# A change to a kernel

A Trainium2 kernel in raw Bass. Each change is traced through the code before it is run; then its result is given, and at the end why.

## The inputs

From the reference program:

~~~python
kernel_name = 'mk_decoder_postln_d1_seqx_r4_ecc4c3'
~~~

The reference program's inputs, by name, type and shape:

~~~text
x: float32 [32, 256, 256]
ctx_1024: float32 [32, 120, 256]
fside_1xSxS2_0: float32 [1, 256, 120]
L0_attn_Wq: float32 [256, 256]
L0_attn_Wk: float32 [16, 256]
L0_attn_Wv: float32 [16, 256]
L0_xattn_W1: float32 [256, 256]
L0_xattn_b1: float32 [256]
L0_xattn_W2: float32 [256, 256]
L0_xattn_b2: float32 [256]
L0_ffn_Wg: float32 [8, 256]
L0_ffn_W1: float32 [8, 1024, 256]
L0_ffn_b1: float32 [8, 1024]
L0_ffn_Wo: float32 [256, 512]
L0_ffn_bo: float32 [256]
~~~

## The kernel

This version passes the check below. Parts that the changes do not touch are left out, as marked.

~~~python
from contextlib import ExitStack
import numpy as np
import concourse.bass as bass
from concourse import mybir
F32 = mybir.dt.float32
BF16 = mybir.dt.bfloat16
F32R = mybir.dt.float32r
U32 = mybir.dt.uint32
ALU = mybir.AluOpType
ACT = mybir.ActivationFunctionType
AX = mybir.AxisListType
P = 128
# ... lines 13 to 15 left out
KROWS = 96
MROWS = 3
class Step:
    def __init__(self, j, r):
        self.j, self.r = j, r
    def back(self, k):
        return Step(self.j, self.r - k)
    @property
    def fixed(self):
# ... lines 25 to 37 left out
def attention(nc, ctx, io, dram):
    B, S, D = io["x"].shape
    SC = io["context"].shape[1]
    NH = 16
    DK = D // NH
    DC = D // P
    QC = S // P
    E = io["wg_t"].shape[1]
    UNITS = 16
    SELF_SCALE = DK ** -0.5
    CROSS_SCALE = D ** -0.5
    GROUP = 4 * SC
    NGROUP = B // 4
    STRIDE = dram["stride"]
    def sb(name, shape, dt=F32):
        return ctx.enter_context(nc.sbuf_tensor(name, shape, dt))
    def ps(name, shape, dt=F32):
# ... lines 55 to 60 stand in the diff
    neg_one = sb("neg_one", [P, QC])
    eps_c = sb("eps_c", [P, QC])
    one_c = sb("one_c", [P, 1])
    wq = sb("wq", [P, DC, D])
    wk = sb("wk", [P, DC, KROWS])
    wv = sb("wv", [P, DC, DK])
    wg = sb("wg", [P, DC, E])
# ... lines 68 to 99 stand in the diff
    xres = sb("xres", [P, 2, QC, D])
    y1 = sb("y1", [P, 2, QC, D])
# ... lines 102 to 137 left out
    before = sb("before", [P, P], BF16)
# ... lines 139 to 143 left out
    base = dram["base"]
    psS = ps("psS", [P, 2, 512])
    psT = ps("psT", [P, 2, 512])
    psO = ps("psO", [P, 2, 512])
# ... lines 148 to 154 stand in the diff
        "dispatched0", "dispatched1",
        "q_projected", "kv_projected", "max_scored", "m_transposed", "scored", "pv_done", "att_transposed",
        "x1_transposed", "cross_scored", "cprob_transposed", "cross_out", "x2_transposed", "gate_scored", "counted",
        "q1_cast", "kv_cast", "k_mid", "m_copied", "exp_done", "att_copied", "x1t_copied", "cross_exp",
# ... lines 159 to 164 left out
    sm = {n: sem(n) for n in names}
    def wait(eng, name, value):
        if isinstance(value, int) and value <= 0:
            return
        eng.wait_ge(sm[name], value)
# ... lines 170 to 172 left out
    def active(b):
        return not b.fixed or 0 <= b.n < B
    def clamp(b):
        return Step(0, B - 1) if b.fixed and b.n >= B else b
    def pipeline(eng, step):
        for r in range(8):
            step(Step(0, r))
        with eng.Fori(2, B // 4) as j:
            for r in range(4):
# ... lines 182 to 208 stand in the diff
                sp.dma_start(xt[:, b.s2], io["x_t"][bass.ds(b.n, 1)].rearrange("o (c p) s -> p (o c) s", p=P)
# ... lines 210 to 215 stand in the diff
                sp.dma_start(dram["sum"][0:B * S, :].rearrange("(b s) d -> b s d", s=S)[bass.ds(b.n, 1)].rearrange("o (c p) d -> p (o c) d", p=P), x2[:, b.s2, :, 0:D]
                             ).then_inc(sm[f"x2_stored{b.s2}"], 16)
            b = t.back(3)
            if active(b):
                wait(sp, "y1_ready", done(b.back(2)))
                sp.dma_start(xres[:, b.s2], io["x"][bass.ds(b.n, 1)].rearrange("o (c p) d -> p (o c) d", p=P)
# ... lines 222 to 228 left out
            if active(b):
                wait(sp, "m_copied", done(b))
                sp.dma_start(qstack[KROWS:KROWS + MROWS, b.s4], mrows[:, b.s2]).then_inc(sm[f"m_stacked{b.s2}"], 16)
            b = t
            if active(b):
                wait(sp, "q1_cast", done(b))
                wait(sp, "q_split", done(b, 2))
                sp.dma_start(dram["q"][b.s2].rearrange("t (c p) s -> p t c s", p=P), qpart[:, b.s2]
                             ).then_inc(sm["q_stored"], 16)
                wait(sp, "q_stored", done(b, 16))
                wait(sp, "scored", done(b.back(4), UNITS))
                for i, part in enumerate(QPART):
# ... lines 241 to 246 stand in the diff
    @block.gpsimd
    def _(pool):
# ... lines 249 to 271 left out
        pool.tensor_copy(ident_b[:, :], ident[:, :]).then_inc(sm["consts_made"], 1)
# ... lines 273 to 280 left out
        def step(t):
            b7, b6, b4 = t.back(7), t.back(6), t.back(4)
            if active(b6):
                wait(pool, "slots_ready", done(b7))
                rstd(b6, "var2_ready", mv2, vare2, nmean2, rstd2, shift2, "rstd2_ready")
            if active(b7):
                if not active(b6):
                    wait(pool, "slots_ready", done(b7))
                for c in range(QC):
                    for k in range(2):
                        pool.indirect_dma_start(
                            out=dram["lists"], out_offset=bass.IndirectOffsetOnAxis(
                                ap=slots[:, b7.s2, 2 * c + k:2 * c + k + 1], axis=0),
                            in_=x2[:, b7.s2, c, :], in_offset=None).then_inc(sm[f"dispatched{b7.s2}"], 16)
            b = t
            if active(b):
                wait(pool, "q_rest", done(b))
                wait(pool, "q_stored", done(b.back(2), 16))
                pool.tensor_tensor(qpart[:, b.s2, 1], qrest[:, b.s2], one_c[:, :].unsqueeze(2).to_broadcast([P, DC, S]),
                                   ALU.mult).then_inc(sm["q_split"], 1)
                wait(pool, "q_split", 2 * b.n + 1)
                pool.tensor_tensor(qpart[:, b.s2, 2], qrest[:, b.s2], qpart[:, b.s2, 1], ALU.subtract
                                   ).then_inc(sm["q_split"], 1)
            if active(b4):
                wait(pool, "att_normed", done(b4, 2))
                wait(pool, f"xres_loaded{b4.s2}", 16 * b4.half + 16)
                pool.tensor_tensor(y1[:, b4.s2], att[:, b4.s2], xres[:, b4.s2], ALU.add).then_inc(sm["y1_ready"], 1)
                rstd(b4, "var1_ready", mv1, vare1, nmean1, rstd1, shift1, "rstd1_ready")
        pipeline(pool, step)
        for s in range(2):
            pool.wait_ge(sm[f"dispatched{s}"], 2 * QC * 16 * (B // 2))
# ... lines 312 to 353 stand in the diff
        bank_b = {"q_projected": ("q_rest", 0, 1, 1), "x2_transposed": ("x2t_copied", 6, 1, 1),
                  "gate_scored": ("gate_link", 6, 7, 1), "kv_projected": ("k_rest", 0, 1, 1),
                  "cprob_transposed": ("cprobt_copied", 5, 1, 1), "counted": ("slot_link", 6, 3, 1)}
        def bank_read(bank, t, use):
            order = list(bank)
            i = order.index(use)
            for k in range(len(order)) if t.fixed else ((i - 1) % len(order),):
# ... lines 361 to 374 left out
        def pv(b, w):
            g, kc = w // 2, w % 2
            wait(pe, "exp_done", UNITS * b.n + 4 * w + 4)
            if kc == 0:
                wait(pe, "att_copied", 2 * b.n + g - 1)
            for i in range(4):
                last = mm(psO[32 * i:32 * i + 32, g, :], vaug[:, b.s4, kc, :], probs[:, (4 * w + i) % PT, :],
                          start=kc == 0, stop=kc == 1)
            last.then_inc(sm["pv_done"], 1)
# ... lines 384 to 389 stand in the diff
                    wait(pe, "x1_ready", done(b5))
                    bank_read(bank_a, t, "x1_transposed")
                    for c in range(QC):
                        for k in range(DC):
                            last = nc.tensor.transpose(psA[:, k * S + c * P:k * S + (c + 1) * P],
# ... lines 395 to 422 left out
                if u == 6 and active(b2):
                    wait(pe, "m_split", done(b2))
# ... lines 425 to 473 left out
                if active(b1):
                    if u == 0:
                        wait(pe, f"q_stacked{b1.s2}", 6 * 16 * (b1.half + 1))
                        wait(pe, "k_split", done(b1))
                    wait(pe, "max_reduced", UNITS * b1.n + u - 1)
# ... lines 479 to 484 left out
                if active(b3):
# ... lines 486 to 488 left out
                    wait(pe, "exp_done", UNITS * b3.n + u - 1)
                    heads = qstack[0:KROWS + MROWS, b3.s4, 8 * g + i:8 * g + i + 5:4, :]
                    mm(psT[:, u % 2, :], kstack[0:KROWS + MROWS, b3.s4, kc * P:(kc + 1) * P], heads,
# ... lines 492 to 516 stand in the diff
                last = nc.scalar.activation(x[:, b.s2, c, 0:D], y[:, b.s2, c, :], ACT.Identity,
                                            scale=rs[:, b.s2, c:c + 1], bias=shift[:, b.s2, c:c + 1])
            last.then_inc(sm[name], 1)
        def copy_att(b, g):
            wait(act, "pv_done", 4 * b.n + 2 * g + 2)
            wait(act, "att_transposed", 2 * b.n + g - 1)
            copy(att_t[:, g, :], psO[:, g, :]).then_inc(sm["att_copied"], 1)
# ... lines 524 to 529 stand in the diff
                    norm(x1, rstd1, shift1, y1, b5, "rstd1_ready", "x1_ready")
                if u == 2 and active(b4):
                    copy_att(b4, 1)
                if u == 2 and active(b5):
                    wait(act, "x1_transposed", done(b5))
                    wait(act, "cross_scored", done(b5.back(2)))
                    copy(x1t[:, b5.s2].rearrange("p c s -> p (c s)"), psA[:, :]).then_inc(sm["x1t_copied"], 1)
                if u == 3 and active(t):
                    wait(act, "q_projected", done(t))
                    wait(act, "q_stored", done(t.back(2), 16))
                    copy(qpart[:, t.s2, 0].rearrange("p c s -> p (c s)"), psB[:, :]).then_inc(sm["q1_cast"], 1)
# ... lines 541 to 545 left out
                if u == 6 and active(b6):
                    wait(act, "x2_transposed", done(b6))
                    wait(act, "gate_scored", done(b6.back(2)))
                    copy(x2t[:, b6.s2].rearrange("p c s -> p (c s)"), psB[:, :]).then_inc(sm["x2t_copied"], 1)
                if u == 7 and active(b2):
                    wait(act, "m_transposed", done(b2))
                    wait(act, f"m_stacked{b2.s2}", 16 * b2.half)
                    copy(mrows[:, b2.s2], psA[0:MROWS * NH * QC, 0:P // 2].bitcast(BF16)).then_inc(sm["m_copied"], 1)
# ... lines 554 to 562 left out
                if u == 10 and active(t):
                    wait(act, "kv_projected", done(t))
                    wait(act, "pv_done", 4 * (t.n - 3))
                    wait(act, "scored", UNITS * (t.n - 3))
                    copy(vaug[:, t.s4, :, 0:DK], psB[:, S:S + QC * DK].rearrange("p (c d) -> p c d", c=QC))
                    copy(kstack[0:KROWS, t.s4], psB[0:KROWS, 0:S]).then_inc(sm["kv_cast"], 1)
# ... lines 569 to 577 left out
                if u == 12 and active(t):
                    wait(act, "k_rest", done(t))
                    copy(kstack[32:64, t.s4], krest[32:64, t.s2])
                    copy(ksmall[64:80, t.s2], krest[64:80, t.s2]).then_inc(sm["k_mid"], 1)
                if u == 13 and active(b5):
                    wait(act, "cprob_transposed", done(b5))
                    wait(act, "cross_out", done(b5.back(2)))
                    copy(cprob_t[:, b5.s2], psB[0:SC, 0:S]).then_inc(sm["cprobt_copied"], 1)
                if active(b3):
                    wait(act, "scored", UNITS * b3.n + u + 1)
                    if u % 4 == 0:
                        wait(act, "pv_done", 4 * b3.n + u // 4 - 1)
                    nc.scalar.activation(probs[:, u % PT, :], psT[:, u % 2, :], ACT.Exp, scale=SELF_SCALE
# ... lines 591 to 610 stand in the diff
        def stats(y, out, b, name):
# ... lines 612 to 620 left out
        def att_reciprocal(b, g):
            view, rec = att_view(b, g)
            wait(dve, "att_transposed", 2 * b.n + g + 1)
            v.reciprocal(rec, view[:, :, :, DK]).then_inc(sm["den_ready"], 1)
# ... lines 625 to 631 left out
        def split_max(b, k):
            m, r, part = negmax[:, b.s2], mrest[:, b.s2], mpart[:, b.s2]
            if k == 0:
                wait(dve, "max_reduced", UNITS * (b.n + 1))
                wait(dve, "m_transposed", done(b.back(2)))
                v.tensor_copy(part[:, 0], m).then_inc(sm["m_link"], 1)
                return
            wait(dve, "m_link", 3 * b.n + k)
            if k == 1:
                v.tensor_tensor(r, m, part[:, 0], ALU.subtract).then_inc(sm["m_link"], 1)
            elif k == 2:
                v.tensor_copy(part[:, 1], r).then_inc(sm["m_link"], 1)
            else:
                v.tensor_tensor(part[:, 2], r, part[:, 1], ALU.subtract).then_inc(sm["m_split"], 1)
        def step(t):
# ... lines 647 to 652 stand in the diff
                    wait(dve, "gate_max", done(b6))
                if u == 13 and active(b4):
                    wait(dve, "stats1_ready", done(b4))
                if active(b1):
                    wait(dve, "max_scored", UNITS * b1.n + u + 1)
                    c, hp = u // 8, u % 8
                    v.tensor_reduce(negmax[:, b1.s2, 2 * hp:2 * hp + 2, c],
                                    psS[:, u % 2, :].rearrange("p (h k) -> p h k", h=2), AX.X, ALU.max, negate=True
# ... lines 661 to 671 left out
                if u == 1 and active(b7):
                    wait(dve, "slot_link", 3 * b7.n + 2)
                    v.tensor_reduce(slotf[:, b7.s2], chosen[:, b7.s2], AX.X, ALU.add).then_inc(sm["slot_link"], 1)
# ... lines 675 to 686 left out
                if u == 4 and active(b5):
                    wait(dve, "cross_scored", done(b5))
                    wait(dve, "cross_exp", done(b5.back(2)))
                    v.scalar_tensor_tensor(cscore[:, b5.s2], psA[:, 0:QC * SC].rearrange("p (c k) -> p c k", c=QC),
                                           CROSS_SCALE, mask[:, :, :], ALU.mult, ALU.add).then_inc(sm["score_link"], 1)
# ... lines 692 to 739 left out
                if u == 12 and active(b6):
                    wait(dve, "gate_exp", done(b6))
                    v.scalar_tensor_tensor(gden[:, b6.s2], gsum[:, b6.s2], GATE_EPS, gtop[:, b6.s2, :, 0], ALU.mult,
                                           ALU.add).then_inc(sm["gate_link"], 1)
# ... lines 744 to 759 left out
                if u == 14 and active(b5):
                    wait(dve, "crec_ready", done(b5))
                    wait(dve, "cross_out", done(b5))
                    for c in range(QC):
# ... lines 764 to 769 stand in the diff
                for c in range(QC):
# ... lines 771 to 773 left out
                if not b6.fixed or b6.n >= 2:
                    v.tensor_scalar(x2[:, b6.s2, :, D + E], x2[:, b6.s2, :, D + E], float(2 * S), None, ALU.add)
# ... lines 776 to 780 left out
                v.tensor_tensor(then, count[:, QC, :], now, ALU.add).then_inc(sm["slot_link"], 1)
        pipeline(dve, step)
def experts(nc, ctx, io, dram):
    base = dram["base"]
    T, D = dram["sum"].shape
    T -= P
    E, _, H2 = io["f1_t"].shape
    H = H2 // 2
    DC, HC = D // P, H // P
    ROW = D + E + 1
    STRIDE = dram["stride"]
    TILES = 2 * T // P + E
    def sb(name, shape, dt=F32):
        return ctx.enter_context(nc.sbuf_tensor(name, shape, dt))
    def ps(name, shape, dt=F32):
# ... lines 796 to 807 stand in the diff
    upto = sb("upto", [P, E])
# ... lines 809 to 815 left out
    exp_tab = sb("exp_tab", [P, TILES], I32)
    pad_place = sb("pad_place", [P, E])
# ... lines 818 to 824 stand in the diff
    g = sb("g", [P, 2, H])
# ... lines 826 to 830 left out
    gt_hi = sb("gt_hi", [P, 2, HC * P], F32R)
    gt_lo = sb("gt_lo", [P, 2, HC * P], F32R)
# ... lines 833 to 835 left out
    psG = ps("psG", [P, 512])
# ... lines 837 to 843 stand in the diff
             "xet_rounded", "xet_split", "sig_ready", "gt_rounded", "gt_split",
             "hb_ready", "ha_ready", "g_ready", "yb_ready", "y_ready", "token_ready", "summed"]
    sm = {n: ctx.enter_context(nc.semaphore(n)) for n in names}
    def wait(eng, name, value):
        if isinstance(value, int) and value <= 0:
            return
        eng.wait_ge(sm[name], value)
    def done(i, per=1):
        return per * (i.n + 1)
    def active(i):
        return not i.fixed or 0 <= i.n < TILES
    def pipeline(eng, step):
        for r in range(8):
            step(Step(0, r))
        with eng.Fori(2, TILES // 4) as j:
            for r in range(4):
# ... lines 860 to 879 stand in the diff
        def step(t):
            if active(t):
                wait(sp, "y_ready", done(t.back(4)))
                row = sp.value_load(row_tab[0:1, bass.ds(t.n, 1)], min_val=0, max_val=E * STRIDE)
                sp.dma_start(xe[:, t.s4], dram["lists"][bass.ds(row, P), :]).then_inc(sm[f"xe_loaded{t.s4}"], 16)
        pipeline(sp, step)
    @block.gpsimd
    def _(pool):
        pool.memset(ident[:, :], 0.0)
        pool.memset(pad[:, :], 0.0).then_inc(sm["consts_made2"], 1)
# ... lines 890 to 893 left out
        pool.wait_ge(sm["consts_made2"], 1)
        pool.affine_select(out=ident[:, :], in_=ident[:, :], compare_op=ALU.not_equal, fill=1.0, base=0,
                           pattern=[[-1, P]], channel_multiplier=1)
        pool.iota(pad[:, ROW - 1:ROW], pattern=[[0, 1]], base=T, channel_multiplier=1,
                  allow_small_or_imprecise_dtypes=True).then_inc(sm["consts_made2"], 1)
        pool.wait_ge(sm["consts_made2"], 2)
        pool.dma_start(dram["lists"][E * STRIDE:E * STRIDE + P, :], pad[:, :]).then_inc(sm["pads_written"], 16)
        pool.dma_start(dram["sum"][T:T + P, :], pad[:, 0:D]).then_inc(sm["pads_written"], 16)
        pool.wait_ge(sm["pad_rows_ready"], 1)
# ... lines 903 to 908 stand in the diff
                wait(pool, "y_ready", done(o))
                wait(pool, "summed", 16 * o.n)
                wait(pool, "yb_ready", done(i))
                pool.tensor_tensor(y[:, i.s2], yb[:, i.s2], weight[:, i.s4].to_broadcast([P, D]), ALU.mult
                                   ).then_inc(sm["y_ready"], 1)
            if active(o):
                if o.fixed and not active(i):
                    wait(pool, "y_ready", done(o))
                    wait(pool, "summed", 16 * o.n)
                pool.indirect_dma_start(out=dram["sum"], out_offset=bass.IndirectOffsetOnAxis(
                    ap=token[:, o.s4:o.s4 + 1], axis=0), in_=y[:, o.s2], in_offset=None, compute_op=ALU.add
                    ).then_inc(sm["summed"], 16)
        pipeline(pool, step)
        pool.wait_ge(sm["summed"], 16 * TILES)
    @block.tensor
    def _(pe):
# ... lines 925 to 931 stand in the diff
                part = slice(k * P, (k + 1) * P)
                mm(out, hi[:, part], w_hi[:, k, columns], start=k == 0, stop=False)
                mm(out, hi[:, part], w_lo[:, k, columns], start=False, stop=False)
            lo_ready()
# ... lines 936 to 942 stand in the diff
                wait(pe, "xet_split", done(i.back(1)))
                for k in range(DC):
                    last = nc.tensor.transpose(psX[:, k * P:(k + 1) * P], xe[:, i.s4, k * P:(k + 1) * P], ident[:, :])
# ... lines 946 to 952 stand in the diff
                        lambda: wait(pe, "xet_split", done(i))).then_inc(sm["b_product"], 1)
            o = t.back(2)
            if active(o):
                wait(pe, "g_ready", done(o))
                wait(pe, "gt_split", done(o.back(1)))
                for k in range(HC):
                    last = nc.tensor.transpose(psG[:, k * P:(k + 1) * P], g[:, o.s2, k * P:(k + 1) * P], ident[:, :])
                last.then_inc(sm["g_transposed"], 1)
            if active(i):
# ... lines 962 to 967 stand in the diff
                product(psY[:, o.s2, 0:D], gt_hi[:, o.s2], gt_lo[:, o.s2], wo_hi, wo_lo, HC, slice(0, D),
                        lambda: wait(pe, "gt_split", done(o))).then_inc(sm["y_product"], 1)
        pipeline(pe, step)
    @block.scalar
    def _(act):
        copy = nc.scalar.copy
# ... lines 974 to 981 stand in the diff
                wait(act, "x_transposed", done(i))
                wait(act, "a_product", done(i.back(2)))
                copy(xet_hi[:, i.s2], psX[:, 0:D]).then_inc(sm["xet_rounded"], 1)
            o = t.back(2)
            if active(o):
                wait(act, "g_transposed", done(o))
                wait(act, "y_product", done(o.back(2)))
                copy(gt_hi[:, o.s2], psG[:, :]).then_inc(sm["gt_rounded"], 1)
            i = t.back(1)
            if active(i):
                wait(act, "hb_ready", done(i))
                wait(act, "g_ready", done(i.back(2)))
                nc.scalar.activation(sig[:, i.s2], hb[:, i.s2], ACT.Sigmoid).then_inc(sm["sig_ready"], 1)
        pipeline(act, step)
    @block.vector
    def _(dve):
        v = nc.vector
        links = 0
        def link(ins):
            nonlocal links
            links += 1
            ins.then_inc(sm["table_link"], 1)
            dve.wait_ge(sm["table_link"], links)
        dve.wait_ge(sm["consts_made2"], 2)
        last = base[:, 0, :]
        link(v.tensor_scalar(pad_place[:, :], last, partition[:, :], None, ALU.add))
        v.tensor_copy(pad_rows[:, :], pad_place[:, :]).then_inc(sm["pad_rows_ready"], 1)
# ... lines 1009 to 1018 left out
        for e in range(E):
            link(v.tensor_scalar(past[:, :], number[:, :], upto[:, e:e + 1], None, ALU.is_ge))
            link(v.scalar_tensor_tensor(rowf[:, :], past[:, :], skip[:, e:e + 1], rowf[:, :], ALU.mult, ALU.add))
            link(v.tensor_tensor(expf[:, :], expf[:, :], past[:, :], ALU.add))
        v.tensor_scalar(row_tab[:, :], rowf[:, :], float(E * STRIDE), None, ALU.min).then_inc(sm["tables_ready"], 1)
        v.tensor_scalar(exp_tab[:, :], expf[:, :], float(E - 1), None, ALU.min).then_inc(sm["tables_ready"], 1)
        dve.wait_ge(sm["tables_ready"], 2)
        dve.wait_ge(sm["wo_rounded"], 1)
# ... lines 1027 to 1039 stand in the diff
                wait(dve, "xet_rounded", done(x))
                v.tensor_tensor(xet_lo[:, x.s2], psX[:, 0:D], xet_hi[:, x.s2].bitcast(F32), ALU.subtract
                                ).then_inc(sm["xet_split"], 1)
            if active(i):
                e = dve.value_load(exp_tab[0:1, bass.ds(i.n, 1)], min_val=0, max_val=E - 1)
# ... lines 1045 to 1051 left out
                v.tensor_copy(weight[:, i.s4], xe[:, i.s4, bass.ds(e + D, 1)]).then_inc(sm["token_ready"], 1)
# ... lines 1053 to 1064 left out
            if active(o):
                wait(dve, "y_product", done(o))
                wait(dve, "y_ready", done(o.back(2)))
                v.tensor_tensor(yb[:, o.s2], psY[:, o.s2, 0:D], bo[:, :], ALU.add).then_inc(sm["yb_ready"], 1)
        pipeline(dve, step)
def final_norm(nc, ctx, io, dram):
    T, D = dram["sum"].shape
    T -= P
    QC = 4
    B = T // (P * QC)
    def sb(name, shape, dt=F32):
        return ctx.enter_context(nc.sbuf_tensor(name, shape, dt))
# ... lines 1077 to 1086 left out
    sm = {n: ctx.enter_context(nc.semaphore(n)) for n in names}
    def wait(eng, name, value):
        if isinstance(value, int) and value <= 0:
            return
        eng.wait_ge(sm[name], value)
    def active(b):
        return not b.fixed or 0 <= b.n < B
# ... lines 1094 to 1105 left out
    def _(sp):
        def step(t):
            if active(t):
                wait(sp, "normed", t.n - 3)
                sp.dma_start(total[:, t.s4], rows[bass.ds(t.n, 1)].rearrange("o p c d -> (o p) c d")
                             ).then_inc(sm[f"total_loaded{t.s4}"], 16)
        pipeline(sp, step)
    @block.scalar
    def _(act):
        def step(t):
            b = t.back(2)
            if active(b):
                wait(act, "normed", b.n + 1)
                act.dma_start(out[bass.ds(b.n, 1)].rearrange("o p c d -> (o p) c d"), result[:, b.s4]
                              ).then_inc(sm[f"result_stored{b.s4}"], 16)
        pipeline(act, step)
        for s in range(4):
            act.wait_ge(sm[f"result_stored{s}"], 16 * (B // 4))
    @block.gpsimd
    def _(pool):
# ... lines 1126 to 1128 left out
        def step(t):
            b = t.back(1)
            if active(b):
                wait(pool, "var3_ready", b.n + 1)
                pool.tensor_tensor(vare[:, b.s4], mv[:, b.s4, :, 1], eps_c[:, :], ALU.add).then_inc(sm["rstd3_ready"], 1)
                wait(pool, "rstd3_ready", 2 * b.n + 1)
                pool.tensor_tensor(rstd[:, b.s4], vare[:, b.s4], neg_half[:, :], ALU.pow).then_inc(sm["rstd3_ready"], 1)
        pipeline(pool, step)
    @block.vector
    def _(dve):
        v = nc.vector
        def step(t):
            if active(t):
                wait(dve, f"total_loaded{t.s4}", 16 * (t.j + t.r // 4) + 16)
                for c in range(QC):
                    last = v.bn_stats(stats[:, t.s4, c, :], total[:, t.s4, c, :])
                last.then_inc(sm["stats3_ready"], 1)
                wait(dve, "stats3_ready", t.n + 1)
            b = t.back(2)
            if active(b):
                wait(dve, "rstd3_ready", 2 * b.n + 2)
                wait(dve, f"result_stored{b.s4}", 16 * (b.j + b.r // 4))
                for c in range(QC):
                    last = v.tensor_scalar(result[:, b.s4, c, :], total[:, b.s4, c, :], mv[:, b.s4, c, 0:1],
                                           rstd[:, b.s4, c:c + 1], ALU.subtract, ALU.mult)
                last.then_inc(sm["normed"], 1)
            if active(t):
                for c in range(QC):
                    last = v.bn_aggr(mv[:, t.s4, c, :], stats[:, t.s4, c, :])
                last.then_inc(sm["var3_ready"], 1)
        pipeline(dve, step)
# ... lines 1160 to 1165 stand in the diff
        dram = {
            "q": nc.dram_tensor("q_parts", (2, 3, D, S), BF16, kind="Internal").ap(),
# ... lines 1168 to 1176 stand in the diff
def kernel(**inputs):
    from concourse import bacc
    from concourse.bass_utils import run_bass_kernel_spmd
    a = {k: np.asarray(v) for k, v in inputs.items()}
    D = a["x"].shape[2]
# ... lines 1182 to 1201 left out
    arrays, io = {}, {}
    for name, array in laid.items():
        array = np.ascontiguousarray(array)
        arrays[f"in_{name}"] = array
        io[name] = nc.dram_tensor(f"in_{name}", array.shape, mybir.dt.from_np(array.dtype), kind="ExternalInput").ap()
# ... lines 1207 to 1210 left out
~~~

## The check

Each version is built for the chip and then run in the instruction-level simulator with its race detector on. The run must end, and the outputs must be finite and agree with the reference within bounds. A version can fail by a data race, a semaphore race, a deadlock, NaN or inf, wrong values, a read of memory that it has not written, or a refusal by the build. The simulator fills memory that was never written with NaN and refuses most reads of bytes that still belong to an earlier tile.

## Change 1, to the kernel above

~~~diff
--- before.py
+++ after.py
@@ -55,6 +55,18 @@
         return ctx.enter_context(nc.psum_tensor(name, shape, dt))
     def sem(name):
         return ctx.enter_context(nc.semaphore(name))
+    qstack = sb("qstack", [P, 4, NH, S], BF16)
+    with (nc.sbuf_tensor("w1", [P, DC, D], F32) as w1, nc.sbuf_tensor("w2t", [P, DC, D], F32) as w2t,
+          nc.sbuf_tensor("wc", [P, DC, D], F32) as wc, nc.sbuf_tensor("gram", [P, DC, D], F32) as gram,
+          nc.sbuf_tensor("ctx_t", [P, DC, 2, GROUP], F32) as ctx_t):
+        pass
+    PT = 8
+    probs = sb("probs", [P, PT, 2 * S])
+    xt = sb("xt", [P, 2, DC, S])
+    qpart = sb("qpart", [P, 2, 3, DC, S], BF16)
+    qrest = sb("qrest", [P, 2, DC, S])
+    krest = sb("krest", [P, 2, S])
+    kstack = sb("kstack", [P, 4, S], BF16)
     ident = sb("ident", [P, P])
     ident_b = sb("ident_b", [P, P], BF16)
     neg_half = sb("neg_half", [P, QC])
@@ -68,32 +80,19 @@
     mask = sb("mask", [P, QC, SC])
     ones_row = sb("ones_row", [1, P])
     iota_e = sb("iota_e", [P, QC, E])
-    w1 = sb("w1", [P, DC, D])
-    w2t = sb("w2t", [P, DC, D])
     b1c = sb("b1c", [P, DC])
     b2c = sb("b2c", [P, DC])
-    wc = sb("wc", [P, DC, D])
     cvec = sb("cvec", [P, DC])
-    gram = sb("gram", [P, DC, D])
     uvec = sb("uvec", [P, DC])
     cc = sb("cc", [1, 1])
-    ctx_t = sb("ctx_t", [P, DC, 2, GROUP])
     keymap = sb("keymap", [P, DC, B * SC])
     keybias = sb("keybias", [1, B * SC])
-    xt = sb("xt", [P, 2, DC, S])
-    qpart = sb("qpart", [P, 2, 3, DC, S], BF16)
-    qrest = sb("qrest", [P, 2, DC, S])
-    krest = sb("krest", [P, 2, S])
     ksmall = sb("ksmall", [P, 2, S], BF16)
-    qstack = sb("qstack", [P, 4, NH, S], BF16)
-    kstack = sb("kstack", [P, 4, S], BF16)
     vaug = sb("vaug", [P, 4, QC, 32])
     negmax = sb("negmax", [P, 2, NH, QC])
     mrest = sb("mrest", [P, 2, NH, QC])
     mpart = sb("mpart", [P, 2, MROWS, NH, QC], BF16)
     mrows = sb("mrows", [MROWS * NH * QC, 2, P], BF16)
-    PT = 8
-    probs = sb("probs", [P, PT, 2 * S])
     att_t = sb("att_t", [P, 2, 2 * S])
     rden = sb("rden", [P, 2, QC * 8])
     att = sb("att", [P, 2, QC, D])
@@ -148,7 +147,7 @@
     psA = ps("psA", [P, 512])
     psB = ps("psB", [P, 512])
     names = [
-        "setup_loaded", "ctx_group_even", "ctx_group_odd", "consts_made", "wc_product", "c_product", "wc_copied", "gram_product",
+        "projections_loaded", "setup_loaded", "ctx_group_even", "ctx_group_odd", "consts_made", "wc_product", "c_product", "wc_copied", "gram_product",
         "gram_copied", "keymap_product", "keymap_copied",
         "xt_loaded0", "xt_loaded1", "xres_loaded0", "xres_loaded1", "ctxv_loaded0", "ctxv_loaded1",
         "q_stored", "q_stacked0", "q_stacked1", "m_stacked0", "m_stacked1", "x2_stored0", "x2_stored1",
@@ -182,27 +181,45 @@
                 step(Step(j, r))
         for r in range(7):
             step(Step(B // 4, r))
+    def load_context_group(eng, g):
+        name = "ctx_group_odd" if g % 2 else "ctx_group_even"
+        eng.dma_start(ctx_t[:, :, g % 2, :], io["context_t"][:, g * GROUP:(g + 1) * GROUP].rearrange("(c p) k -> p c k", p=P)
+                      ).then_inc(sm[name], 16)
+    def context_group(t, u):
+        places = [(0, UNITS)] * 2 + [(n, k) for n in (1, 2) for k in (3, 8, 13)]
+        return [g for g in range(NGROUP) if t.fixed and (t.n, u) == places[g]]
     block = ctx.enter_context(nc.Block())
     @block.sync
     def _(sp):
-        for dst, src in (
-            (wq, io["wq_t"].rearrange("(c p) o -> p c o", p=P)), (wv, io["wv_t"].rearrange("(c p) o -> p c o", p=P)),
-            (w1, io["w1"].rearrange("(c p) o -> p c o", p=P)), (w2t, io["w2_t"].rearrange("(c p) o -> p c o", p=P)),
-            (wg, io["wg_t"].rearrange("(c p) o -> p c o", p=P)), (mask, io["mask"].rearrange("(c p) k -> p c k", p=P)),
-        ):
-            sp.dma_start(dst[:, :, :], src).then_inc(sm["setup_loaded"], 16)
-        for dst, src in ((b1c, io["b1"]), (b2c, io["b2"])):
-            sp.dma_start(dst[:, :], src).then_inc(sm["setup_loaded"], 16)
+        for dst, src in ((wq, io["wq_t"].rearrange("(c p) o -> p c o", p=P)),
+                         (wv, io["wv_t"].rearrange("(c p) o -> p c o", p=P))):
+            sp.dma_start(dst[:, :, :], src).then_inc(sm["projections_loaded"], 16)
         for k in range(KROWS // DK):
             sp.dma_start(wk[:, :, k * DK:(k + 1) * DK],
-                         io["wk_t"].rearrange("(c p) o -> p c o", p=P)).then_inc(sm["setup_loaded"], 16)
-        for g in range(NGROUP):
-            if g >= 2:
-                sp.wait_ge(sm["keymap_product"], g - 1)
-            name = "ctx_group_odd" if g % 2 else "ctx_group_even"
-            sp.dma_start(ctx_t[:, :, g % 2, :],
-                         io["context_t"][:, g * GROUP:(g + 1) * GROUP].rearrange("(c p) k -> p c k", p=P)
-                         ).then_inc(sm[name], 16)
+                         io["wk_t"].rearrange("(c p) o -> p c o", p=P)).then_inc(sm["projections_loaded"], 16)
+        def load_setup():
+            for dst, src in (
+                (w1, io["w1"].rearrange("(c p) o -> p c o", p=P)), (w2t, io["w2_t"].rearrange("(c p) o -> p c o", p=P)),
+                (wg, io["wg_t"].rearrange("(c p) o -> p c o", p=P)), (mask, io["mask"].rearrange("(c p) k -> p c k", p=P)),
+            ):
+                sp.dma_start(dst[:, :, :], src).then_inc(sm["setup_loaded"], 16)
+            for dst, src in ((b1c, io["b1"]), (b2c, io["b2"])):
+                sp.dma_start(dst[:, :], src).then_inc(sm["setup_loaded"], 16)
+            for g in range(2):
+                load_context_group(sp, g)
+        def load_experts(t):
+            H2 = dram["b1"].shape[1] // E
+            if t.n == B + 1:
+                sp.dma_start(dram["bo"][:, :], io["bo"].unsqueeze(0).to_broadcast([P, D])).then_inc(dram["biases_loaded"], 16)
+                for e in range(E):
+                    sp.dma_start(dram["b1"][:, e * H2:(e + 1) * H2], io["f1_b"][e].unsqueeze(0).to_broadcast([P, H2])
+                                 ).then_inc(dram["biases_loaded"], 16)
+            if t.n == B + 3:
+                wait(sp, "pv_done", 4 * B)
+                wait(sp, "exp_done", UNITS * B)
+                for e in range(E):
+                    sp.dma_start(dram["w1_raw"][:, :, e * H2:(e + 1) * H2], io["f1_t"][e].rearrange("(c p) h -> p c h", p=P)
+                                 ).then_inc(dram["w1_loaded"][e], 16)
         def load_xt(b):
             if active(b):
                 wait(sp, "kv_projected", done(b.back(2)))
@@ -210,6 +227,8 @@
                              ).then_inc(sm[f"xt_loaded{b.s2}"], 16)
         def step(t):
             load_xt(t)
+            if t.fixed and t.n == 0:
+                load_setup()
             b = t.back(6)
             if active(b):
                 wait(sp, "x2_ready", done(b))
@@ -241,6 +260,8 @@
                     sp.dma_start(qstack[i * DK:(i + 1) * DK, b.s4],
                                  dram["q"][b.s2, part].rearrange("(h d) s -> d h s", d=DK)
                                  ).then_inc(sm[f"q_stacked{b.s2}"], 16)
+            if t.fixed:
+                load_experts(t)
         pipeline(sp, step)
         for s in range(2):
             sp.wait_ge(sm[f"x2_stored{s}"], 16 * (B // 2))
@@ -312,42 +333,44 @@
     @block.tensor
     def _(pe):
         mm = nc.tensor.matmul
-        pe.wait_ge(sm["setup_loaded"], 16 * (8 + KROWS // DK))
-        for oc in range(DC):
+        pe.wait_ge(sm["projections_loaded"], 16 * (2 + KROWS // DK))
+        pe.wait_ge(sm["consts_made"], 1)
+        def fold_projections():
+            pe.wait_ge(sm["setup_loaded"], 16 * 6)
+            for oc in range(DC):
+                for k in range(DC):
+                    last = mm(psO[:, oc, 0:D], w2t[:, k, oc * P:(oc + 1) * P], w1[:, k, :], start=k == 0,
+                              stop=k == DC - 1)
+            last.then_inc(sm["wc_product"], 1)
+            for oc in range(DC):
+                for k in range(DC):
+                    last = mm(psT[:, 0, oc:oc + 1], w2t[:, k, oc * P:(oc + 1) * P], b1c[:, k:k + 1], start=k == 0,
+                              stop=k == DC - 1)
+            last.then_inc(sm["c_product"], 1)
+            pe.wait_ge(sm["wc_copied"], 2)
+            for ic in range(DC):
+                for k in range(DC):
+                    mm(psO[:, ic, 0:D], wc[:, k, ic * P:(ic + 1) * P], wc[:, k, :], start=k == 0, stop=k == DC - 1)
+            for ic in range(DC):
+                for k in range(DC):
+                    mm(psT[:, 1, ic:ic + 1], wc[:, k, ic * P:(ic + 1) * P], cvec[:, k:k + 1], start=k == 0,
+                       stop=k == DC - 1)
             for k in range(DC):
-                last = mm(psS[:, oc, 0:D], w2t[:, k, oc * P:(oc + 1) * P], w1[:, k, :], start=k == 0, stop=k == DC - 1)
-        last.then_inc(sm["wc_product"], 1)
-        for oc in range(DC):
-            for k in range(DC):
-                last = mm(psT[:, 0, oc:oc + 1], w2t[:, k, oc * P:(oc + 1) * P], b1c[:, k:k + 1], start=k == 0,
-                          stop=k == DC - 1)
-        last.then_inc(sm["c_product"], 1)
-        pe.wait_ge(sm["wc_copied"], 2)
-        for ic in range(DC):
-            for k in range(DC):
-                mm(psS[:, ic, 0:D], wc[:, k, ic * P:(ic + 1) * P], wc[:, k, :], start=k == 0, stop=k == DC - 1)
-        for ic in range(DC):
-            for k in range(DC):
-                mm(psT[:, 1, ic:ic + 1], wc[:, k, ic * P:(ic + 1) * P], cvec[:, k:k + 1], start=k == 0,
-                   stop=k == DC - 1)
-        for k in range(DC):
-            last = mm(psO[0:1, 0, 0:1], cvec[:, k:k + 1], cvec[:, k:k + 1], start=k == 0, stop=k == DC - 1)
-        last.then_inc(sm["gram_product"], 1)
-        pe.wait_ge(sm["gram_copied"], 2)
-        for g in range(NGROUP):
+                last = mm(psA[0:1, 0:1], cvec[:, k:k + 1], cvec[:, k:k + 1], start=k == 0, stop=k == DC - 1)
+            last.then_inc(sm["gram_product"], 1)
+            pe.wait_ge(sm["gram_copied"], 2)
+        def map_contexts(g):
             pe.wait_ge(sm["ctx_group_odd" if g % 2 else "ctx_group_even"], 16 * (g // 2 + 1))
             if g >= 1:
                 pe.wait_ge(sm["keymap_copied"], 3 * g)
             for ic in range(DC):
                 for k in range(DC):
-                    mm(psS[:, ic, 0:GROUP], gram[:, k, ic * P:(ic + 1) * P], ctx_t[:, k, g % 2, :],
+                    mm(psO[:, ic, 0:GROUP], gram[:, k, ic * P:(ic + 1) * P], ctx_t[:, k, g % 2, :],
                        start=k == 0, stop=k == DC - 1)
             for k in range(DC):
                 last = mm(psT[0:1, 0, 0:GROUP], uvec[:, k:k + 1], ctx_t[:, k, g % 2, :], start=k == 0,
                           stop=k == DC - 1)
             last.then_inc(sm["keymap_product"], 1)
-        pe.wait_ge(sm["keymap_copied"], 3 * NGROUP)
-        pe.wait_ge(sm["consts_made"], 1)
         bank_a = {"x1_transposed": ("x1t_copied", 5, 1, 1), "cross_scored": ("score_link", 5, 1, 1),
                   "m_transposed": ("m_copied", 2, 1, 1), "att_transposed0": ("att_normed", 4, 2, 1),
                   "att_transposed1": ("att_normed", 4, 2, 2), "cross_out": ("y2_ready", 5, 1, 1)}
@@ -384,6 +407,8 @@
         def step(t):
             b1, b2, b3, b4, b5, b6 = (t.back(k) for k in range(1, 7))
             for u in range(UNITS):
+                for g in context_group(t, u):
+                    map_contexts(g)
                 if u == 1 and active(b4):
                     pv(b4, 3)
                 if u == 1 and active(b5):
@@ -492,25 +517,34 @@
                        start=True, stop=True).then_inc(sm["scored"], 1)
                     if u % 4 == 1 and u > 4:
                         pv(b3, u // 4 - 1)
+            if t.fixed and t.n == 0:
+                fold_projections()
+            for g in context_group(t, UNITS):
+                map_contexts(g)
+            if t.fixed and t.n == 3 - 1:
+                wait(pe, "keymap_copied", 3 * NGROUP)
         pipeline(pe, step)
     @block.scalar
     def _(act):
         copy = nc.scalar.copy
         act.wait_ge(sm["consts_made"], 1)
-        act.wait_ge(sm["wc_product"], 1)
-        for oc in range(DC):
-            last = copy(wc[:, oc, :], psS[:, oc, 0:D])
-        last.then_inc(sm["wc_copied"], 1)
-        act.wait_ge(sm["gram_product"], 1)
-        for ic in range(DC):
-            last = copy(gram[:, ic, :], psS[:, ic, 0:D])
-        last.then_inc(sm["gram_copied"], 1)
-        act.wait_ge(sm["gram_copied"], 2)
-        for g in range(NGROUP):
+        def copy_projections():
+            act.wait_ge(sm["wc_product"], 1)
+            for oc in range(DC):
+                last = copy(wc[:, oc, :], psO[:, oc, 0:D])
+            last.then_inc(sm["wc_copied"], 1)
+            act.wait_ge(sm["gram_product"], 1)
+            for ic in range(DC):
+                last = copy(gram[:, ic, :], psO[:, ic, 0:D])
+            last.then_inc(sm["gram_copied"], 1)
+            act.wait_ge(sm["gram_copied"], 2)
+        def copy_keymap(g):
             act.wait_ge(sm["keymap_product"], g + 1)
             for ic in range(DC):
-                nc.scalar.activation(keymap[:, ic, g * GROUP:(g + 1) * GROUP], psS[:, ic, 0:GROUP], ACT.Identity,
+                nc.scalar.activation(keymap[:, ic, g * GROUP:(g + 1) * GROUP], psO[:, ic, 0:GROUP], ACT.Identity,
                                      bias=uvec[:, ic:ic + 1]).then_inc(sm["keymap_copied"], 1)
+            if g + 2 < NGROUP:
+                load_context_group(act, g + 2)
         def norm(x, rs, shift, y, b, ready, name):
             wait(act, ready, done(b, 3))
             for c in range(QC):
@@ -524,6 +558,8 @@
         def step(t):
             b2, b3, b4, b5, b6 = (t.back(k) for k in range(2, 7))
             for u in range(UNITS):
+                for g in context_group(t, u):
+                    copy_keymap(g)
                 if u == 0 and active(b5):
                     wait(act, "y2_ready", done(b5.back(2)))
                     wait(act, "x1_transposed", done(b5.back(2)))
@@ -591,20 +627,25 @@
                                          ).then_inc(sm["exp_done"], 1)
                     if u == 11:
                         copy_att(b3, 0)
+            if t.fixed and t.n == 0:
+                copy_projections()
+            for g in context_group(t, UNITS):
+                copy_keymap(g)
         pipeline(act, step)
     @block.vector
     def _(dve):
         v = nc.vector
         v.memset(kstack[KROWS:KROWS + MROWS], 1.0)
         dve.wait_ge(sm["consts_made"], 1)
-        dve.wait_ge(sm["setup_loaded"], 16 * (8 + KROWS // DK))
-        dve.wait_ge(sm["c_product"], 1)
-        v.tensor_tensor(cvec[:, :], psT[:, 0, 0:DC], b2c[:, :], ALU.add).then_inc(sm["wc_copied"], 1)
-        dve.wait_ge(sm["gram_product"], 1)
-        v.tensor_copy(uvec[:, :], psT[:, 1, 0:DC])
-        v.tensor_copy(cc[:, :], psO[0:1, 0, 0:1]).then_inc(sm["gram_copied"], 1)
-        dve.wait_ge(sm["gram_copied"], 2)
-        for g in range(NGROUP):
+        def copy_vectors():
+            dve.wait_ge(sm["setup_loaded"], 16 * 6)
+            dve.wait_ge(sm["c_product"], 1)
+            v.tensor_tensor(cvec[:, :], psT[:, 0, 0:DC], b2c[:, :], ALU.add).then_inc(sm["wc_copied"], 1)
+            dve.wait_ge(sm["gram_product"], 1)
+            v.tensor_copy(uvec[:, :], psT[:, 1, 0:DC])
+            v.tensor_copy(cc[:, :], psA[0:1, 0:1]).then_inc(sm["gram_copied"], 1)
+            dve.wait_ge(sm["gram_copied"], 2)
+        def copy_keybias(g):
             dve.wait_ge(sm["keymap_product"], g + 1)
             v.tensor_scalar(keybias[:, g * GROUP:(g + 1) * GROUP], psT[0:1, 0, 0:GROUP], cc[:, :], None, ALU.add
                             ).then_inc(sm["keymap_copied"], 1)
@@ -647,6 +688,8 @@
             b1, b2, b4, b5, b6, b7 = (t.back(k) for k in (1, 2, 4, 5, 6, 7))
             gate = lambda k: dve.wait_ge(sm["gate_link"], done(b6, 7, k))
             for u in range(UNITS):
+                for g in context_group(t, u):
+                    copy_keybias(g)
                 if u == 1 and active(b6):
                     wait(dve, "stats2_ready", done(b6))
                 if u == 9 and active(b6):
@@ -764,6 +807,10 @@
                         last = v.scalar_tensor_tensor(y2[:, b5.s2, c, :], psA[:, c * D:(c + 1) * D],
                                                       crec[:, b5.s2, c:c + 1], x1[:, b5.s2, c, :], ALU.mult, ALU.add)
                     last.then_inc(sm["y2_ready"], 1)
+            if t.fixed and t.n == 0:
+                copy_vectors()
+            for g in context_group(t, UNITS):
+                copy_keybias(g)
             if active(b6):
                 gate(7)
                 wait(dve, "hot_ready", done(b6))
@@ -796,12 +843,11 @@
         return ctx.enter_context(nc.psum_tensor(name, shape, dt))
     I32 = mybir.dt.int32
     ident = sb("ident2", [P, P])
+    w1_lo = sb("w1_lo", [P, DC, E * H2], F32R)
     w1_hi = sb("w1_hi", [P, DC, E * H2], F32R)
-    w1_lo = sb("w1_lo", [P, DC, E * H2], F32R)
-    b1 = sb("f_b1", [P, E * H2])
+    w1_raw, b1, bo = dram["w1_raw"], dram["b1"], dram["bo"]
     wo_hi = sb("wo_hi", [P, HC, D], F32R)
     wo_lo = sb("wo_lo", [P, HC, D], F32R)
-    bo = sb("f_bo", [P, D])
     cnt = sb("cnt", [P, E])
     cnti = sb("cnti", [P, E], I32)
     ntile = sb("ntile", [P, E])
@@ -818,7 +864,7 @@
     pad_rows = sb("pad_rows", [P, E], U32)
     pad = sb("pad", [P, ROW])
     partition = sb("partition", [P, 1])
-    with nc.sbuf_tensor("w1_raw", [P, 2, DC, H2], F32) as w1_raw, nc.sbuf_tensor("wo_raw", [P, HC, D], F32) as wo_raw:
+    with nc.sbuf_tensor("wo_raw", [P, HC, D], F32) as wo_raw:
         pass
     xe = sb("xe", [P, 4, ROW])
     hb = sb("hb", [P, 2, H])
@@ -837,7 +883,7 @@
     psHa = ps("psHa", [P, 2, 512])
     psHb = ps("psHb", [P, 2, 512])
     psY = ps("psY", [P, 2, 512])
-    names = ["weights_loaded", "wo_loaded", "w1_loaded0", "w1_loaded1", "consts_made2", "pads_made", "pads_written", "table_link", "tables_ready", "pad_rows_ready",
+    names = ["wo_loaded", "w1_split_pool", "consts_made2", "pads_made", "pads_written", "table_link", "tables_ready", "pad_rows_ready",
              "xe_loaded0", "xe_loaded1", "xe_loaded2", "xe_loaded3",
              "x_transposed", "b_product", "a_product", "g_transposed", "y_product",
              "w1_rounded", "w1_split", "wo_rounded", "wo_split",
@@ -860,20 +906,16 @@
                 step(Step(j, r))
         for r in range(4):
             step(Step(TILES // 4, r))
+    POOL_SPLITS = (1, 4, 6)
+    def split_w1(ops, eng, e, name):
+        part = slice(e * H2, (e + 1) * H2)
+        eng.wait_ge(sm["w1_rounded"], e + 1)
+        ops.tensor_tensor(w1_lo[:, :, part], w1_raw[:, :, part], w1_hi[:, :, part].bitcast(F32), ALU.subtract
+                          ).then_inc(sm[name], 1)
     block = ctx.enter_context(nc.Block())
     @block.sync
     def _(sp):
-        sp.dma_start(bo[:, :], io["bo"].unsqueeze(0).to_broadcast([P, D])).then_inc(sm["weights_loaded"], 16)
         sp.dma_start(wo_raw[:, :, :], io["wo_t"].rearrange("(c p) d -> p c d", p=P)).then_inc(sm["wo_loaded"], 16)
-        for e in range(E):
-            if e >= 2:
-                sp.wait_ge(sm["w1_split"], e - 1)
-            sp.dma_start(w1_raw[:, e % 2], io["f1_t"][e].rearrange("(c p) h -> p c h", p=P)
-                         ).then_inc(sm[f"w1_loaded{e % 2}"], 16)
-        for e in range(E):
-            sp.dma_start(b1[:, e * H2:(e + 1) * H2], io["f1_b"][e].unsqueeze(0).to_broadcast([P, H2])
-                         ).then_inc(sm["weights_loaded"], 16)
-        sp.wait_ge(sm["w1_split"], E)
         sp.wait_ge(sm["wo_split"], 1)
         sp.wait_ge(sm["tables_ready"], 2)
         sp.wait_ge(sm["pads_written"], 16 * (E + 2))
@@ -903,6 +945,8 @@
         for e in range(E):
             pool.indirect_dma_start(out=dram["lists"], out_offset=bass.IndirectOffsetOnAxis(
                 ap=pad_rows[:, e:e + 1], axis=0), in_=pad[:, :], in_offset=None).then_inc(sm["pads_written"], 16)
+        for e in POOL_SPLITS:
+            split_w1(pool, pool, e, "w1_split_pool")
         def step(t):
             i, o = t.back(2), t.back(3)
             if active(i):
@@ -925,7 +969,8 @@
         mm = nc.tensor.matmul
         pe.wait_ge(sm["consts_made2"], 2)
         pe.wait_ge(sm["tables_ready"], 2)
-        pe.wait_ge(sm["w1_split"], E)
+        pe.wait_ge(sm["w1_split"], E - len(POOL_SPLITS))
+        pe.wait_ge(sm["w1_split_pool"], len(POOL_SPLITS))
         pe.wait_ge(sm["wo_split"], 1)
         def product(out, hi, lo, w_hi, w_lo, chunks, columns, lo_ready):
             for k in range(chunks):
@@ -936,7 +981,13 @@
             for k in range(chunks):
                 last = mm(out, lo[:, k * P:(k + 1) * P], w_hi[:, k, columns], start=False, stop=k == chunks - 1)
             return last
-        def step(t):
+        def load_expert(i):
+            return pe.value_load(exp_tab[0:1, bass.ds(i.n, 1)], min_val=0, max_val=E - 1)
+        ahead = []
+        def step(t):
+            i = t.back(1)
+            if active(i):
+                e = ahead.pop() if ahead else load_expert(i)
             i = t
             if active(i):
                 wait(pe, f"xe_loaded{i.s4}", 16 * (i.j + i.r // 4) + 16)
@@ -946,7 +997,6 @@
                 last.then_inc(sm["x_transposed"], 1)
             i = t.back(1)
             if active(i):
-                e = pe.value_load(exp_tab[0:1, bass.ds(i.n, 1)], min_val=0, max_val=E - 1)
                 wait(pe, "xet_rounded", done(i))
                 wait(pe, "hb_ready", done(i.back(2)))
                 product(psHb[:, i.s2, :], xet_hi[:, i.s2], xet_lo[:, i.s2], w1_hi, w1_lo, DC, bass.ds(e * H2 + H, H),
@@ -962,6 +1012,8 @@
                 wait(pe, "ha_ready", done(i.back(2)))
                 product(psHa[:, i.s2, :], xet_hi[:, i.s2], xet_lo[:, i.s2], w1_hi, w1_lo, DC, bass.ds(e * H2, H),
                         lambda: None).then_inc(sm["a_product"], 1)
+            if active(i) and active(t) and t.r % 4 != 3:
+                ahead.append(load_expert(t))
             if active(o):
                 wait(pe, "gt_rounded", done(o))
                 wait(pe, "yb_ready", done(o.back(2)))
@@ -974,8 +1026,8 @@
         act.wait_ge(sm["wo_loaded"], 16)
         copy(wo_hi[:, :, :], wo_raw[:, :, :]).then_inc(sm["wo_rounded"], 1)
         for e in range(E):
-            act.wait_ge(sm[f"w1_loaded{e % 2}"], 16 * (e // 2 + 1))
-            copy(w1_hi[:, :, e * H2:(e + 1) * H2], w1_raw[:, e % 2]).then_inc(sm["w1_rounded"], 1)
+            act.wait_ge(dram["w1_loaded"][e], 16)
+            copy(w1_hi[:, :, e * H2:(e + 1) * H2], w1_raw[:, :, e * H2:(e + 1) * H2]).then_inc(sm["w1_rounded"], 1)
         def step(t):
             i = t
             if active(i):
@@ -1027,13 +1079,11 @@
         v.tensor_tensor(wo_lo[:, :, :], wo_raw[:, :, :], wo_hi[:, :, :].bitcast(F32), ALU.subtract
                         ).then_inc(sm["wo_split"], 1)
         for e in range(E):
-            block_e = slice(e * H2, (e + 1) * H2)
-            dve.wait_ge(sm["w1_rounded"], e + 1)
-            v.tensor_tensor(w1_lo[:, :, block_e], w1_raw[:, e % 2], w1_hi[:, :, block_e].bitcast(F32), ALU.subtract
-                            ).then_inc(sm["w1_split"], 1)
-        dve.wait_ge(sm["w1_split"], E)
+            if e not in POOL_SPLITS:
+                split_w1(v, dve, e, "w1_split")
+        dve.wait_ge(sm["w1_split"], E - len(POOL_SPLITS))
         dve.wait_ge(sm["wo_split"], 1)
-        dve.wait_ge(sm["weights_loaded"], 16 * (1 + E))
+        dve.wait_ge(dram["biases_loaded"], 16 * (1 + E))
         def step(t):
             x, i, o = t, t.back(1), t.back(2)
             if active(x):
@@ -1160,6 +1210,7 @@
 def decoder_layer(nc, io, out):
     B, S, D = io["x"].shape
     E = io["wg_t"].shape[1]
+    H2 = io["f1_b"].shape[1]
     T = B * S
     stride = T + P
     with ExitStack() as ctx:
@@ -1168,9 +1219,15 @@
             "sum": nc.dram_tensor("sums", (T + P, D), F32, kind="Internal").ap(),
             "lists": nc.dram_tensor("lists", (E * stride + P, D + E + 1), F32, kind="Internal").ap(),
             "base": ctx.enter_context(nc.sbuf_tensor("base", [P, 2, E], F32)),
+            "b1": ctx.enter_context(nc.sbuf_tensor("f_b1", [P, E * H2], F32)),
+            "bo": ctx.enter_context(nc.sbuf_tensor("f_bo", [P, D], F32)),
+            "biases_loaded": ctx.enter_context(nc.semaphore("biases_loaded")),
+            "w1_loaded": [ctx.enter_context(nc.semaphore(f"w1_loaded{e}")) for e in range(E)],
             "stride": stride,
             "out": out,
         }
+        with nc.sbuf_tensor("w1_raw", [P, D // P, E * H2], F32) as w1_raw:
+            dram["w1_raw"] = w1_raw
         for phase in (attention, experts, final_norm):
             with ExitStack() as own:
                 phase(nc, own, io, dram)
~~~

### Trace

1. Hunks in order.
- `qstack` moves first. `w1`, `w2t`, `wc`, `gram`, `ctx_t` are entered and left in a `with ... pass`, then `probs`, `xt`, `qpart`, `qrest`, `krest`, `kstack` follow.
- The old declarations are removed; `projections_loaded` is added.
- SP: projections load first, `load_setup` runs in step 0, `load_experts` runs at t.n = B+1 and B+3.
- PE, ACT, DVE: the projection products move into step 0, the keymap groups into steps 0 to 2. Banks go from psS to psO, and the scalar product to psA.
- Experts: `w1_lo` is declared before `w1_hi`. `w1_raw`, `b1`, `bo` come from `dram`, and old `w1_raw` leaves the temporary `with`.
- SP's loads of `bo`, `w1_raw` and `b1` leave experts. Pool takes splits (1, 4, 6). PE reads expert indices ahead. ACT waits on `dram["w1_loaded"][e]`. DVE splits the rest and waits for `biases_loaded`.
- `decoder_layer` allocates `f_b1`, `f_bo` and semaphores, then enters and leaves `w1_raw` before the phases.

2. Sizes. `wait(pe, q_stacked, 6 * 16 ...)` with KROWS 96 gives DK = 16, D = 256, DC = 2. `x1t` viewed as `p (c s)` filled from psA[:, :] gives S = 256, QC = 2. `copy(gt_hi[:, o.s2], psG[:, :])` gives H = 512, H2 = 1024. E is at least 7 from POOL_SPLITS; 8 is taken for the arithmetic.

3. Attention aliasing of the setup tensors. `qstack` is 4·16·256·2 = 32768 bytes. The five setup tensors take 4·2048 + 16·GROUP, at most 16384 with SC = 128, and `probs` takes 8·512·4 = 16384. So they lie under `probs` alone. Can an exp write `probs` before the last read of `ctx_t` or `gram`? ACT's exp for b3 first occurs at t.n = 3 and waits for `scored`. PE issues that only after `if t.fixed and t.n == 3 - 1: wait(pe, "keymap_copied", 3 * NGROUP)`. The copies follow `keymap_product`, so the matmuls that read `gram` and `ctx_t` have ended. Closed.

4. PSUM in the moved setup. Group g writes psO and psT[0:1, 0]; g ≥ 1 waits for `keymap_copied` 3g, which is two ACT copies and one DVE add per group. Groups 0 and 1 run at the end of step 0; the others run at u = 3, 8, 13 of steps 1 and 2. psT is next used by `scored` at step 3, psO by pv after that. psS has no setup user now, so `max_scored` in step 1 meets nothing. psA[0:1, 0:1] is read by DVE before `gram_copied` reaches 2, and PE waits for 2. Each waits only for work placed earlier on its peers: ACT issues load g+2 after copy g. No cycle.

5. Load of `w1_raw` over attention tensors. `w1_raw` is 2·8·1024·4 = 65536 bytes. From the same start, qstack 32768 + probs 16384 + xt 4096 + qpart 6144 + qrest 4096 + krest 2048 = 65536, so `kstack` is just outside. At t.n = B+3, SP waits for `pv_done` 4B and `exp_done` UNITS·B. The last exps follow all `scored` matmuls, the last readers of `qstack`; the q chain for B-1 lies before them. Printed lines order these reads before the load. The aliasing on this side closes.

6. What occupies the same bytes in experts? The printed `with ... pass` idiom hands space to what is declared next. `base` is 64 bytes, `f_b1` 32768, `f_bo` 1024, so `w1_raw` starts at 33856 if the base is 0, and is given back. In experts, with attention's `own` stack closed, the first allocation is `ident = sb("ident2", [P, P])`, 512 bytes, at 33856 to 34368. Then `w1_lo` occupies 34368 to 99904, and `w1_hi` is beyond it. `w1_raw` spans 33856 to 99392. So `ident2` lies on `w1_raw[:, 0, 0:128]`, which belongs to expert 0, and `w1_lo` is `w1_raw` shifted by 512 bytes rather than exactly in place. Placement from the other end would also lay the first tensor over an end of `w1_raw`. A different E changes lengths, not the 512-byte shift.

7. Is the write of `ident2` ordered with the load? Pool begins experts with `pool.memset(ident[:, :], 0.0)`, with no wait on `w1_loaded`. The DMA was issued by SP in attention with `.then_inc(dram["w1_loaded"][e], 16)`. SP's end of attention waits for `x2_stored` only. The Trainium skill's DMA page says data has landed only once the full 16 increments have arrived, and an engine barrier at the block's end would not supply those. The sole waiter is ACT: `act.wait_ge(dram["w1_loaded"][e], 16)`. So the DMA write of expert 0 and Pool's memset hit the same 512 bytes, and no wait on `w1_loaded` stands between them.

8. Could completion by chance save it? ACT's `copy(w1_hi[...], w1_raw[...])` for e = 0 reads those bytes after `w1_loaded[0]` and `wo_loaded`, and neither comes from Pool. The memset and the affine_select writing the identity are unordered with that read. This is a race on the same bytes, and the identity values would enter `w1_hi`.

9. The split. `split_w1` for e = 0 waits for `w1_rounded` 1, then writes `w1_lo` part 0 over raw columns 128 to 1151: into expert 1's first 128 columns. ACT's copy of e = 1 reads raw 1024 to 2047 with no wait on `w1_split`. Another race. At e = 3, DVE writes into raw 4096 to 4223 while Pool's split of e = 4 reads them, also unordered. Within one instruction, the output runs 128 elements ahead of its input, so later inputs are overwritten: wrong low parts, too.

10. Remaining places. `biases_loaded` reaches 16·(1+E) and DVE waits for exactly that; `f_b1` and `f_bo` are held throughout. PE's split count is E-3 plus 3. `ahead` is popped in the next step, and `t.r % 4 != 3` stops it crossing the loop edge. In the last fixed steps `active(t)` guards the push. These close. Pool's subtraction has SBUF operands only, legal for that engine.

11. Weighing. Attention is expected to run. The first fault met is at the start of experts: the memset of `ident2` against ACT's copy, then the shifted `w1_lo` writes. Wrong values would follow, but no schedule supplies the missing order, so the race detector should report first.

Verdict before the run: it fails with a data race (chance of passing: 6 in 100).

### Result

The version read memory that it had not written, or went out of bounds.

~~~text
RuntimeError: Attempt to read data for sbuf tensor w1_raw (id: 9) accessed memory that's potentially conflicting with
  - ident2 (line 841, 
~~~

## Trying a fix

Step 6 found this fault, and step 8 its read. The message, cut after "line 841,", names `ident2`, made by the return of `sb` in `experts` on that line, over `w1_raw` (id 9). A repair must start `w1_lo` where `w1_raw` starts, which also cures step 9.

~~~diff
--- before.py
+++ after.py
@@ -843,6 +843,6 @@
         return ctx.enter_context(nc.psum_tensor(name, shape, dt))
     I32 = mybir.dt.int32
+    w1_lo = sb("w1_lo", [P, DC, E * H2], F32R)
     ident = sb("ident2", [P, P])
-    w1_lo = sb("w1_lo", [P, DC, E * H2], F32R)
     w1_hi = sb("w1_hi", [P, DC, E * H2], F32R)
     w1_raw, b1, bo = dram["w1_raw"], dram["b1"], dram["bo"]
~~~

With `w1_lo` first, it covers `w1_raw` exactly: same start, shape and element size. `ident2` and `w1_hi` fall behind it. Each split writes only its own expert's bytes, element on element, after `w1_rounded` e + 1. The space total and all counts stay as they were. The risk is a second fault that the stop hid: an unprinted last reader under the early load, or a refusal of the subtraction in place. Passing is likely. Chance of passing: 85 in 100.

The patched version passed the check.

The run confirms that with `w1_lo` declared first the check finds neither a foreign read nor a race; the patched version was not run on a chip. The patch cures the fault: it changes only the order of two declarations, adds no wait, and gives up nothing of the change, since the early load and the overlay in place both remain. The printed lines show no other place to mend.

## Why change 1 failed

The rule comes from the message and the check: a read through one tensor must not find bytes that another tensor has written over. Sharing an address is not enough by itself, since `w1_lo` overlays the released buffer in the patched version. Before the change, `experts` entered its raw buffer after `ident2`, `w1_hi` and `w1_lo`, so none of them could lie on it.

A chip would be harmed (not run). If Pool's writes of `ident2` land between the load and ACT's copy of expert 0, that expert's weights hold zeros or identity values.

The trace in hindsight. Step 11 went wrong: "the race detector should report first". Steps 6 to 8 had the overlap and the read of the foreign bytes. Step 11 assumed, unchecked, that the missing order would be reported before that read. The printed check names both a data race and a refusal of reads of another tile's bytes. The overlay exists in every schedule: if Pool's write comes after the load and before ACT's copy of expert 0, that copy is such a read. So the refused read deserved the higher rank.

The patched version has none of the races of steps 8 and 9: `ident2` is off `w1_raw`, and `w1_lo` coincides with it, so no part reaches into the next expert.

To carry over. When a buffer is released early so that a later tensor overlays it in place, compute the start of each tensor declared next: the intended partner must start where the buffer starts, with the same shape and size. If another tensor that lies on it is written between the load and the last read of the buffer, expect a refused read, and a race too where nothing orders that write with the load and the read.
